# Layer-normalised gated unit, cross-attention and a capacity-limited top-2 mixture of experts

A Trainium2 kernel in raw Bass, and a series of changes to it. Each change is traced through the code, then its result is given.

The kernel works on 800 tokens, as 8 rows of 100. It runs a gated unit, a cross-attention over 361 context positions, and 8 experts that each take 240 token slots. Every engine has its own program, and named semaphores order them: the Sync engine loads the expert weights through four `raw` slots, GPSIMD computes `rstd` and issues the gathers and scatter-adds, and the Tensor engine runs transposes and matmuls into eight PSUM banks. The Scalar and Vector engines empty those banks, the Scalar engine writing the high half of each split operand and the Vector engine the low half. In the expert phase `pe_xeT`, `xe_hi`, `xe_lo`, `pe_hid`, `hid_hi_ready`, `hid_lo_ready` and `pe_y` carry each expert from one engine to the next.

## The inputs

The reference program's inputs, by name, type and shape:

~~~text
x: float32 [8, 100, 256]
ctx_768: float32 [8, 361, 192]
L0_attn_a_logit: float32 [256]
L0_attn_W_dx: float32 [272, 256]
L0_attn_b_dx: float32 [256]
L0_attn_W_x: float32 [272, 256]
L0_attn_b_x: float32 [256]
L0_attn_W_gx: float32 [256, 256]
L0_attn_b_gx: float32 [256]
L0_attn_W_ga: float32 [256, 256]
L0_attn_b_ga: float32 [256]
L0_attn_W_o: float32 [256, 256]
L0_attn_b_o: float32 [256]
L0_xattn_Wq: float32 [256, 256]
L0_xattn_bq: float32 [256]
L0_xattn_Wk: float32 [192, 256]
L0_xattn_bk: float32 [256]
L0_xattn_Wv: float32 [192, 256]
L0_xattn_bv: float32 [256]
L0_xattn_Wo: float32 [256, 256]
L0_xattn_bo: float32 [256]
L0_ffn_Wg: float32 [256, 8]
L0_ffn_bg: float32 [8]
L0_ffn_W1: float32 [8, 256, 1024]
L0_ffn_b1: float32 [8, 1024]
L0_ffn_W2: float32 [8, 1024, 256]
L0_ffn_b2: float32 [8, 256]
~~~

## The kernel

This version passes the check below. Parts that the changes do not touch are left out, as marked.

~~~python
from contextlib import ExitStack
import concourse.bass as bass
import numpy as np
from concourse import mybir
F32 = mybir.dt.float32
F32R = mybir.dt.float32r
BF16 = mybir.dt.bfloat16
U32 = mybir.dt.uint32
ALU = mybir.AluOpType
ACT = mybir.ActivationFunctionType
AX = mybir.AxisListType
B, S, D = 8, 100, 256
C, DC = 361, 192
E, F, TOPK = 8, 1024, 2
PE_DIM = 16
CAP = -(-12 * B * S * TOPK // (10 * E))
HD = 32
EPS = 1e-5
P = 128
KD, KF = D // P, F // P
T = B * S
NG, GB = 2, B // 2
GT = GB * S
NC = 3
CR = -(-C // NC)
CP = NC * CR
CE = C + 1
DA = DC + 1
DB = DA - P
HR = CAP // 2
NH = 2 * E
KB = TOPK * B
OUT_ROWS = T + CAP
NQ = 5
RAW = 4
SCALE = 1.0 / float(np.sqrt(HD))
C_ID = 0
C_LM = C_ID + P
C_ONE = C_LM + S
C_MASK = C_ONE + P
C_EXP = C_MASK + P
C_TOKH = C_EXP + P
C_TOKL = C_TOKH + KB
C_ROW = C_TOKL + KB
C_SPARE = C_ROW + HR
C_ALL = C_SPARE + NH
V_LOGIT, V_BGX, V_BGA, V_BQ, V_BV, V_B1 = 0, 2, 4, 6, 8, 10
V_ALL = V_B1 + E * KF
R_PE, R_WX, R_WDX, R_BO = 0, S, S + D, S + 2 * D
R_ALL = S + 3 * D
L_X, L_DX, L_GX, L_GA, L_O = range(5)
A_WQ, A_WK, A_WV, A_WO = 0, D, D + DA, D + DA + DC
A_ALL = A_WO + D
def layer_kernel(nc, x, consts, vectors, rows, w_lru, w_att, y_turned, y_rows, wg, bg, w1, w2, b2,
                 xn_dram, out):
    with ExitStack() as ctx, ExitStack() as front:
        def sb(name, shape, dt=F32, where=ctx):
            return where.enter_context(nc.sbuf_tensor(name, shape, dt))
        def sem(name):
            return ctx.enter_context(nc.semaphore(name))
        bank = [ctx.enter_context(nc.psum_tensor(f"bank{i}", [P, 512], F32)) for i in range(8)]
# ... lines 62 to 75 left out
        def split_slot(i):
            w1_hi[i] = sb(f"w1_hi{i}", [P, KD, F], F32R)
            w1_lo[i] = sb(f"w1_lo{i}", [P, KD, F], F32R)
            w2_hi[i] = sb(f"w2_hi{i}", [P, KF, D], F32R)
            w2_lo[i] = sb(f"w2_lo{i}", [P, KF, D], F32R)
        split_slot(0)
        def fb(name, shape, dt=F32):
            return sb(name, shape, dt, front)
        rows_sb = fb("rows_sb", [PE_DIM + 2, R_ALL])
# ... lines 85 to 139 left out
        put_idx = sb("put_idx", [HR, NH], U32)
        get_idx = sb("get_idx", [HR, NH], U32)
        xe = sb("xe", [HR, 2, 2, D])
        xeT_hi = [sb(f"xeT_hi{i}", [P, KD, CAP], F32R) for i in range(2)]
        xeT_lo = [sb(f"xeT_lo{i}", [P, KD, CAP], F32R) for i in range(2)]
        hid = sb("hid", [P, KF, CAP])
        hid_hi = [sb(f"hid_hi{i}", [P, KF, CAP], F32R) for i in range(2)]
        hid_lo = [sb(f"hid_lo{i}", [P, KF, CAP], F32R) for i in range(2)]
        y_sb = sb("y_sb", [HR, 2, 2, D])
        ident = cst[:, C_ID:C_ID + P]
        ones = cst[:, C_ONE:C_ONE + P]
        ld_x = [sem(f"ld_x{g}") for g in range(NG)]
        ld_small, ld_rows, ld_lru, ld_att, ld_yT, ld_yr, ld_moe = (
            sem(n) for n in ("ld_small", "ld_rows", "ld_lru", "ld_att", "ld_yT", "ld_yr", "ld_moe"))
        ld_raw = [sem(f"ld_raw{i}") for i in range(RAW)]
        st_xn, st_out = sem("st_xn"), sem("st_out")
        v_chain, a_chain, p_chain = sem("v_chain"), sem("a_chain"), sem("p_chain")
        var_ready, rstd_ready, xn_ready = sem("var_ready"), sem("rstd_ready"), sem("xn_ready")
        nlog_ready, elog_ready, ae_ready, sin_ready = (
            sem(n) for n in ("nlog_ready", "elog_ready", "ae_ready", "sin_ready"))
        pe_tabs, tabs_ready, xt_ready = sem("pe_tabs"), sem("tabs_ready"), sem("xt_ready")
        bvb_ready = sem("bvb_ready")
        pe_turn, turn0_ready, turn1_ready = sem("pe_turn"), sem("turn0_ready"), sem("turn1_ready")
        pe_xh, xh_ready = sem("pe_xh"), sem("xh_ready")
        pe_setup, setup_ready = sem("pe_setup"), sem("setup_ready")
        pe_gate, gate_ready, sq_ready, rt_ready = (
            sem(n) for n in ("pe_gate", "gate_ready", "sq_ready", "rt_ready"))
        gxh_ready, h_ready = sem("gxh_ready"), sem("h_ready")
        pe_x2, x2_ready, xb_ready = sem("pe_x2"), sem("x2_ready"), sem("xb_ready")
        pe_q, q0_ready, q1_ready = sem("pe_q"), sem("q0_ready"), sem("q1_ready")
        pad_ready = sem("pad_ready")
        pe_score, nmax_ready, probs_ready = sem("pe_score"), sem("nmax_ready"), sem("probs_ready")
        pe_pT, pT_ready, pe_z, z_ready = sem("pe_pT"), sem("pT_ready"), sem("pe_z"), sem("z_ready")
        pe_x3, x3_ready = sem("pe_x3"), sem("x3_ready")
        pe_turn3, turn3_ready, pe_logits, lg_ready = (
            sem(n) for n in ("pe_turn3", "turn3_ready", "pe_logits", "lg_ready"))
        dlog_ready, e2_ready = sem("dlog_ready"), sem("e2_ready")
        hot_ready, pe_count, map_ready, pe_map = (
# ... lines 178 to 187 left out
        def tok(g):
            return slice(g * GT, (g + 1) * GT)
        def row_tok(b):
            return slice(b * S, (b + 1) * S)
        def raw_load(eng, u):
            if u >= RAW:
                eng.wait_ge(w_hi, u - RAW + 1)
                eng.wait_ge(w_lo, u - RAW + 1)
            src = (w1 if u % 2 == 0 else w2)[u // 2]
            eng.dma_start(raw[u % RAW][:, :], src).then_inc(ld_raw[u % RAW], 16)
        def split_of(u):
            hi, lo = ((w1_hi, w1_lo), (w2_hi, w2_lo))[u % 2]
            s = (u // 2) % 2
            flat = "p a b -> p (a b)"
            return hi[s][:, :, :].rearrange(flat), lo[s][:, :, :].rearrange(flat)
        @block.sync
        def _(sp):
            sp.dma_start(x_sb[:, 0:GB, :], x[:, 0:GB, :]).then_inc(ld_x[0], 16)
            sp.dma_start(cst[:, :], consts).then_inc(ld_small, 16)
            sp.dma_start(x_sb[:, GB:B, :], x[:, GB:B, :]).then_inc(ld_x[1], 16)
            sp.dma_start(wl[:, L_GX:, :, :], w_lru[:, L_GX:, :, :]).then_inc(ld_lru, 16)
            sp.dma_start(wa[:, :, :], w_att).then_inc(ld_att, 16)
            sp.dma_start(yT[:, :, :], y_turned).then_inc(ld_yT, 16)
            sp.dma_start(yr[:, :, :], y_rows).then_inc(ld_yr, 16)
            sp.dma_start(wg_sb[:, :, :], wg).then_inc(ld_moe, 16)
            sp.dma_start(bg_sb[:, :], bg.to_broadcast([S, E])).then_inc(ld_moe, 16)
            sp.dma_start(b2_sb[:, :, :], b2.unsqueeze(0).to_broadcast([HR, E, D])).then_inc(ld_moe, 16)
            for u in range(RAW):
                raw_load(sp, u)
            sp.wait_ge(ld_moe, 48)
            sp.dma_start(out[T:OUT_ROWS, :].rearrange("(a p) d -> p a d", p=HR),
                         b2_sb[:, 0:2, :]).then_inc(st_out, 16)
            raw_load(sp, RAW)
            raw_load(sp, RAW + 1)
            for g in range(NG):
                bs = slice(g * GB, (g + 1) * GB)
                sp.wait_ge(x3_ready, (g + 1) * GB)
                sp.dma_start(out[tok(g), :].rearrange("(b t) d -> t b d", t=S),
                             x_sb[:, bs, :]).then_inc(st_out, 16)
                sp.wait_ge(xn_ready, 2 * B + (g + 1) * GB)
                sp.dma_start(xn_dram[tok(g), :].rearrange("(b t) d -> t b d", t=S),
                             xn_sb[:, bs, :]).then_inc(st_xn, 16)
            for u in range(RAW + 2, 2 * E):
                raw_load(sp, u)
            sp.wait_ge(st_out, 48)
            sp.wait_ge(st_xn, 32)
        @block.gpsimd
        def _(pool):
            links = [0]
            def link(ins):
                links[0] += 1
                ins.then_inc(p_chain, 1)
                pool.wait_ge(p_chain, links[0])
            def rstd_of(layer, b):
                pool.wait_ge(var_ready, B * layer + b + 1)
                link(pool.tensor_scalar(veps[:, b:b + 1], mv[:, b, 1:2], EPS, None, ALU.add))
                pool.tensor_tensor(rstd[:, b:b + 1], veps[:, b:b + 1], pw[0:S, 0:1], ALU.pow).then_inc(rstd_ready, 1)
            link(pool.memset(pw[:, :], -0.5))
            link(pool.memset(half[:, :], 0.5))
            pool.wait_ge(ld_small, 32)
            pool.tensor_scalar(nlog[:, :], vec[:, V_LOGIT:V_LOGIT + 2], -1.0, 80.0,
                               ALU.mult, ALU.min).then_inc(nlog_ready, 1)
            for b in range(GB + 2):
                rstd_of(0, b)
            pool.wait_ge(ae_ready, 1)
            link(pool.tensor_tensor(s_in[:, :], ae[:, :], ae[:, :], ALU.mult))
            link(pool.tensor_scalar(s_in[:, :], s_in[:, :], -1.0, 1.0, ALU.mult, ALU.add))
            pool.tensor_tensor(s_in[:, :], s_in[:, :], half[:, :], ALU.pow).then_inc(sin_ready, 1)
            for b in range(GB + 2, B):
                rstd_of(0, b)
            pool.memset(probs[:, :, C:CP], 0.0).then_inc(pad_ready, 1)
            pool.wait_ge(tabs_ready, 3)
            for g in range(NG):
                bs = slice(g * GB, (g + 1) * GB)
                pool.wait_ge(xn_ready, (g + 1) * GB)
                pool.tensor_tensor(x_sb[:, bs, :], x_sb[:, bs, :],
                                   dxtab[:, :].unsqueeze(1).to_broadcast([S, GB, D]),
                                   ALU.add).then_inc(xt_ready, 1)
            for g in range(NG):
                for m in range(2):
                    pool.wait_ge(gate_ready, 4 * g + 2 * m + 2)
# ... lines 269 to 271 left out
            for b in range(B):
                rstd_of(1, b)
            for g in range(NG):
                bs = slice(g * GB, (g + 1) * GB)
                pool.wait_ge(xn_ready, B + (g + 1) * GB)
                pool.wait_ge(setup_ready, 5)
                pool.tensor_tensor(x_sb[:, bs, :], x_sb[:, bs, :],
                                   brow[:, :].unsqueeze(1).to_broadcast([S, GB, D]),
                                   ALU.add).then_inc(xb_ready, 1)
            for b in range(B):
                rstd_of(2, b)
            def gather(e):
                if e >= 2:
                    pool.wait_ge(pe_xeT, e - 1)
                for j in range(2):
                    h = 2 * e + j
                    pool.indirect_dma_start(
                        xe[:, e % 2, j, :], None, xn_dram,
                        bass.IndirectOffsetOnAxis(ap=get_idx[:, h:h + 1], axis=0),
                        bounds_check=T - 1, oob_is_err=False).then_inc(got[e % 2], 16)
            def scatter_add(e):
                pool.wait_ge(put, 32 * e) if e else pool.wait_ge(st_out, 48)
                for j in range(2):
                    h = 2 * e + j
                    pool.wait_ge(y_ready, h + 1)
                    pool.indirect_dma_start(
                        out, bass.IndirectOffsetOnAxis(ap=put_idx[:, h:h + 1], axis=0),
                        y_sb[:, e % 2, j, :], None,
                        bounds_check=OUT_ROWS - 1, oob_is_err=True,
                        compute_op=ALU.add).then_inc(put, 16)
# ... lines 302 to 312 left out
        def _(act):
            links = [0]
            def link(ins):
                links[0] += 1
                ins.then_inc(a_chain, 1)
                act.wait_ge(a_chain, links[0])
            def turn_evac(n, src):
                act.wait_ge(pe_turn, 2 * n + 2)
                act.activation(xnT[:, 1, tok(n % 2)], src[:, 0:GT], ACT.Copy).then_inc(turn1_ready, 1)
            def turn_pair_evac(p):
                act.wait_ge(pe_turn3, p + 1)
                act.activation(xnT[:, :, 2 * p * S:2 * (p + 1) * S],
                               bank[2 + p % 2][:, 0:2 * KD * S].rearrange("p (k t) -> p k t", k=KD),
                               ACT.Copy).then_inc(turn3_ready, 1)
            def w_high(u):
                act.wait_ge(ld_raw[u % RAW], 16 * (u // RAW + 1))
                if u >= 4:
                    act.wait_ge(pe_hid if u % 2 == 0 else pe_y,
                                (4 if u % 2 == 0 else 2) * (u // 2 - 1))
                act.activation(split_of(u)[0], raw[u % RAW][:, :], ACT.Copy).then_inc(w_hi, 1)
            act.dma_start(rows_sb[:, :], rows).then_inc(ld_rows, 16)
            act.dma_start(vec[:, :], vectors).then_inc(ld_small, 16)
            act.dma_start(wl[:, 0:L_GX, :, :], w_lru[:, 0:L_GX, :, :]).then_inc(ld_lru, 16)
            act.wait_ge(nlog_ready, 1)
            act.activation(nlog[:, :], nlog[:, :], ACT.Exp).then_inc(elog_ready, 1)
            turn_evac(0, bank[1])
            turn_evac(1, bank[1])
            act.wait_ge(pe_setup, 1)
            act.activation(m_sb[:, :, :], bank[6][:, 0:KD * DA], ACT.Copy)
            act.activation(qb[:, 0:1], bank[6][:, 400:401], ACT.Copy)
            act.activation(qb[0:DB, 1:2], bank[6][0:DB, 401:402], ACT.Copy)
            act.activation(qbs[:, 0:1], bank[6][:, 400:401], ACT.Copy, scale=SCALE)
            act.activation(qbs[0:DB, 1:2], bank[6][0:DB, 401:402], ACT.Copy, scale=SCALE).then_inc(setup_ready, 1)
            act.wait_ge(pe_setup, 2)
            act.activation(wvo[:, 0, :], bank[7][:, 0:D], ACT.Copy).then_inc(setup_ready, 1)
            act.activation(wvo[0:DC - P, 1, :], bank[7][0:DC - P, D:2 * D], ACT.Copy).then_inc(setup_ready, 1)
            act.wait_ge(pe_setup, 3)
            act.activation(brow[:, :], bank[0][0:S, 0:D], ACT.Copy).then_inc(setup_ready, 2)
            for g in range(NG):
                for m in range(2):
                    j = 4 * g + 2 * m
                    act.wait_ge(pe_gate, j + 1)
                    act.activation(ga[:, m, tok(g)], bank[j % 4][:, 0:GT], ACT.Sigmoid,
                                   bias=vec[:, V_BGA + m:V_BGA + m + 1]).then_inc(gate_ready, 1)
                    act.wait_ge(pe_gate, j + 2)
                    act.activation(gx[:, m, tok(g)], bank[(j + 1) % 4][:, 0:GT], ACT.Sigmoid,
                                   bias=vec[:, V_BGX + m:V_BGX + m + 1]).then_inc(gate_ready, 1)
                    act.wait_ge(gate_ready, j + 1)
                    act.activation(rt[:, m, tok(g)], ga[:, m, tok(g)], ACT.Square,
                                   scale=ae[:, m:m + 1]).then_inc(sq_ready, 1)
            for n in range(4):
                act.wait_ge(sq_ready, n + 1)
                act.activation(rt[:, n % 2, tok(n // 2)], rt[:, n % 2, tok(n // 2)], ACT.Sqrt,
                               bias=1.0, scale=-1.0).then_inc(rt_ready, 1)
            w_high(0)
            w_high(1)
            def q_evac(g):
                turn_evac(2 + g, bank[1])
                act.wait_ge(pe_q, 2 * g + 2)
                act.activation(qT[0:DB, 1, tok(g)], bank[3][0:DB, 0:GT], ACT.Identity,
                               bias=qbs[0:DB, 1:2], scale=SCALE).then_inc(q1_ready, 1)
            q_evac(0)
            act.wait_ge(pad_ready, 1)
            for b in range(B):
                act.wait_ge(nmax_ready, b + 1)
                if b >= 2:
                    act.wait_ge(pe_pT, b - 1)
                act.activation(probs[:, b % 2, 0:C], bank[4 + b % 2][0:S, 0:C], ACT.Exp,
                               bias=nmax[:, b:b + 1], accum_out=psums[:, b:b + 1]).then_inc(probs_ready, 1)
                act.wait_ge(pe_pT, b + 1)
                if b >= 2:
                    act.wait_ge(pe_z, b - 1)
                act.activation(pT[:, b % 2, :], bank[6][0:CR, 0:NC * S], ACT.Copy).then_inc(pT_ready, 1)
                act.wait_ge(pe_z, b + 1)
                if b >= 2:
                    act.wait_ge(pe_x3, b - 1)
                act.activation(zT[:, b % 2, 0, :], bank[7][:, 0:S], ACT.Copy)
                act.activation(zT[0:DC - P, b % 2, 1, :], bank[7][0:DC - P, S:2 * S],
                               ACT.Copy).then_inc(z_ready, 1)
                if b == 0:
                    q_evac(1)
                if b >= 4 and b % 2 == 0:
                    turn_pair_evac(b // 2 - 2)
            turn_pair_evac(2)
            turn_pair_evac(3)
            act.wait_ge(dlog_ready, 1)
            act.activation(e2[:, :], dlog[:, :], ACT.Exp).then_inc(e2_ready, 1)
            act.wait_ge(pe_logits, 4)
            w_high(2)
            def xe_high(e):
                act.wait_ge(pe_xeT, e + 1)
                if e >= 2:
                    act.wait_ge(pe_hid, 4 * (e - 1))
                act.activation(xeT_hi[e % 2][:, :, :], bank[6 + e % 2][:, 0:KD * CAP],
                               ACT.Copy).then_inc(xe_hi, 1)
            def hidden(e):
                for f in range(KF):
                    act.wait_ge(pe_hid, 4 * e + f // 2 + 1)
                    if e >= 1:
                        act.wait_ge(hid_lo_ready, 2 * (e - 1) + f // 4 + 1)
                    act.activation(hid[:, f, :], bank[f // 2][:, (f % 2) * CAP:(f % 2 + 1) * CAP],
                                   ACT.Gelu_apprx_tanh,
                                   bias=vec[:, V_B1 + e * KF + f:V_B1 + e * KF + f + 1]).then_inc(hid_ready, 1)
                    if f % 4 == 3:
                        act.wait_ge(hid_ready, KF * e + f + 1)
                        if e >= 2:
                            act.wait_ge(pe_y, 2 * (e - 1))
                        act.activation(hid_hi[e % 2][:, f - 3:f + 1, :], hid[:, f - 3:f + 1, :],
                                       ACT.Copy).then_inc(hid_hi_ready, 1)
            xe_high(0)
            xe_high(1)
            hidden(0)
            for e in range(E):
                if e + 2 < E:
                    xe_high(e + 2)
                if e + 1 < E:
                    w_high(2 * (e + 1) + 1)
                if e + 2 < E:
                    w_high(2 * (e + 2))
                if e + 1 < E:
                    hidden(e + 1)
        @block.tensor
        def _(pe):
            def turn(n, banks):
                g = n % 2
                for b in range(GB):
                    pe.wait_ge(xn_ready, B * (n // 2) + g * GB + b + 1)
                    for k in range(KD):
                        mm = pe.transpose(banks[k][:, row_tok(b)], xn_sb[:, g * GB + b, k * P:(k + 1) * P],
                                          ident[0:S, 0:S])
                        if b == GB - 1:
                            mm.then_inc(pe_turn, 1)
            def lru_mm(dst, w, m, rhs_of):
                for k in range(KD):
                    mm = pe.matmul(dst, wl[:, w, k, m * P:(m + 1) * P], rhs_of(k), start=k == 0, stop=k == KD - 1)
                return mm
            pe.wait_ge(ld_rows, 16)
            for m in range(2):
# ... lines 451 to 457 left out
            def xh_products(g):
                pe.wait_ge(turn0_ready, g + 1)
                pe.wait_ge(turn1_ready, g + 1)
                for m in range(2):
                    lru_mm(bank[2 + 2 * g + m][:, 0:GT], L_X, m, lambda k: xnT[:, k, tok(g)]).then_inc(pe_xh, 1)
# ... lines 463 to 470 left out
            for m, n in ((0, P), (1, DB)):
                for k in range(KD):
                    mm = pe.matmul(bank[6][0:n, 400 + m:401 + m], wa[:, k, A_WK + m * P:A_WK + m * P + n],
                                   vec[:, V_BQ + k:V_BQ + k + 1], start=k == 0, stop=k == KD - 1)
            mm.then_inc(pe_setup, 1)
            pe.wait_ge(tabs_ready, 3)
# ... lines 477 to 482 left out
            for k in range(KD):
                pe.matmul(bank[0][0:S, 0:D], bvb[:, k, :], wa[:, k, A_WO:A_WO + D], start=k == 0, stop=False)
            pe.matmul(bank[0][0:S, 0:D], ones[0:1, 0:S], rows_sb[0:1, R_BO:R_BO + D],
                      start=False, stop=True).then_inc(pe_setup, 1)
            def gate_products(g):
                pe.wait_ge(xh_ready, 2 * g + 2)
                for i, (w, m) in enumerate(((L_GA, 0), (L_GX, 0), (L_GA, 1), (L_GX, 1))):
                    j = 4 * g + i
                    if j == 0:
                        pe.wait_ge(setup_ready, 5)
                    if j >= 4:
                        pe.wait_ge(gate_ready, j - 3)
                    lru_mm(bank[i][:, 0:GT], w, m, lambda k: xh[:, k, tok(g)]).then_inc(pe_gate, 1)
            def dx_products(pair):
                for i in range(2):
                    for k in range(KD):
                        pe.matmul(bank[4 + pair][0:S, i * D:(i + 1) * D], xnT[:, k, row_tok(2 * pair + i)],
                                  wl[:, L_DX, k, :], start=(i == 0 and k == 0), stop=False,
                                  skip_group_check=True)
            def h_products(pair):
                pe.wait_ge(h_ready, 2 * (pair // 2) + 2)
                for i in range(2):
                    for k in range(KD):
                        mm = pe.matmul(bank[4 + pair][0:S, i * D:(i + 1) * D], xh[:, k, row_tok(2 * pair + i)],
                                       wl[:, L_O, k, :], start=False, stop=(i == 1 and k == KD - 1),
                                       skip_group_check=True)
                mm.then_inc(pe_x2, 1)
# ... lines 510 to 516 left out
            def q_products(g):
                pe.wait_ge(turn0_ready, 3 + g)
                pe.wait_ge(turn1_ready, 3 + g)
                if g == 1:
                    pe.wait_ge(q0_ready, 1)
                    pe.wait_ge(q1_ready, 1)
                for m, n in ((0, P), (1, DB)):
                    for k in range(KD):
                        mm = pe.matmul(bank[2 + m][0:n, 0:GT], m_sb[:, k, m * P:m * P + n], xnT[:, k, tok(g)],
                                       start=k == 0, stop=k == KD - 1)
                    mm.then_inc(pe_q, 1)
            def scores(b):
                if b >= 2:
                    pe.wait_ge(probs_ready, b - 1)
                else:
                    pe.wait_ge(x2_ready, 4)
                pe.wait_ge(q0_ready, b // GB + 1)
                pe.wait_ge(q1_ready, b // GB + 1)
                for m, n in ((0, P), (1, DB)):
                    mm = pe.matmul(bank[4 + b % 2][0:S, 0:CE], qT[0:n, m, row_tok(b)],
                                   yT[0:n, m, b * CE:(b + 1) * CE], start=m == 0, stop=m == 1)
                mm.then_inc(pe_score, 1)
            def turn_probs(b):
                pe.wait_ge(probs_ready, b + 1)
                if b >= 1:
                    pe.wait_ge(pT_ready, b)
                for c in range(NC):
                    mm = pe.transpose(bank[6][0:CR, c * S:(c + 1) * S], probs[:, b % 2, c * CR:(c + 1) * CR],
                                      ident[0:S, 0:S])
                mm.then_inc(pe_pT, 1)
            def mix(b):
                pe.wait_ge(pT_ready, b + 1)
                if b >= 1:
                    pe.wait_ge(z_ready, b)
                for m, n in ((0, P), (1, DC - P)):
                    for c in range(NC):
                        mm = pe.matmul(bank[7][0:n, m * S:(m + 1) * S], yr[:, b * NC + c, m * P:m * P + n],
                                       pT[:, b % 2, c * S:(c + 1) * S], start=c == 0, stop=c == NC - 1)
                mm.then_inc(pe_z, 1)
            def project(b):
                pe.wait_ge(z_ready, b + 1)
                if b >= 2:
                    pe.wait_ge(x3_ready, b - 1)
                for m, n in ((0, P), (1, DC - P)):
                    mm = pe.matmul(bank[b % 2][0:S, 0:D], zT[0:n, b % 2, m, :], wvo[0:n, m, :],
                                   start=m == 0, stop=m == 1)
                mm.then_inc(pe_x3, 1)
# ... lines 564 to 576 left out
            def logits(p):
                pe.wait_ge(ld_moe, 48)
                pe.wait_ge(turn3_ready, p + 1)
                for i in range(2):
                    for k in range(KD):
                        c = 2 * KD * S + i * E
                        mm = pe.matmul(bank[2 + p % 2][0:S, c:c + E], xnT[:, k, row_tok(2 * p + i)], wg_sb[:, k, :],
                                       start=k == 0, stop=k == KD - 1)
                mm.then_inc(pe_logits, 1)
# ... lines 586 to 592 left out
            for b in range(B):
# ... lines 594 to 600 left out
                if b >= 1:
                    project(b - 1)
                if b >= 4 and b % 2 == 0:
                    turn3(b // 2 - 2)
                if b >= 5 and b % 2 == 1:
                    logits((b - 5) // 2)
            project(B - 1)
# ... lines 608 to 620 left out
            def split_mm(dst, a, b, first, last):
                pe.matmul(dst, a[0], b[0], start=first, stop=False)
                pe.matmul(dst, a[0], b[1], start=False, stop=False)
                return pe.matmul(dst, a[1], b[0], start=False, stop=last)
            def turn_rows(e):
                pe.wait_ge(got[e % 2], 32 * (e // 2 + 1))
                if e >= 2:
                    pe.wait_ge(xe_lo, e - 1)
                for k in range(KD):
                    for j in range(2):
                        mm = pe.transpose(bank[6 + e % 2][:, k * CAP + j * HR:k * CAP + (j + 1) * HR],
                                          xe[:, e % 2, j, k * P:(k + 1) * P], ident[0:HR, 0:HR])
                mm.then_inc(pe_xeT, 1)
            def up(e):
                pe.wait_ge(xe_lo, e + 1)
                pe.wait_ge(w_lo, 2 * e + 1)
                s = e % 2
                for f in range(KF):
                    if e >= 1 and f % 2 == 0:
                        pe.wait_ge(hid_ready, KF * (e - 1) + f + 2)
                    for k in range(KD):
                        fs = slice(f * P, (f + 1) * P)
                        mm = split_mm(bank[f // 2][:, (f % 2) * CAP:(f % 2 + 1) * CAP],
                                      (w1_hi[s][:, k, fs], w1_lo[s][:, k, fs]),
                                      (xeT_hi[s][:, k, :], xeT_lo[s][:, k, :]), k == 0, k == KD - 1)
                    if f % 2 == 1:
                        mm.then_inc(pe_hid, 1)
            def down(e):
                pe.wait_ge(w_lo, 2 * e + 2)
                s = e % 2
                for j in range(2):
                    if e >= 1:
                        pe.wait_ge(y_ready, 2 * (e - 1) + j + 1)
                    hs = slice(j * HR, (j + 1) * HR)
                    for f in range(KF):
                        if j == 0 and f % 4 == 0:
                            pe.wait_ge(hid_lo_ready, 2 * e + f // 4 + 1)
                        mm = split_mm(bank[4 + j][0:HR, 0:D], (hid_hi[s][:, f, hs], hid_lo[s][:, f, hs]),
                                      (w2_hi[s][:, f, :], w2_lo[s][:, f, :]), f == 0, f == KF - 1)
                    mm.then_inc(pe_y, 1)
            turn_rows(0)
            turn_rows(1)
            up(0)
            for e in range(E):
                if e + 2 < E:
                    turn_rows(e + 2)
                if e + 1 < E:
                    up(e + 1)
                down(e)
        @block.vector
        def _(dve):
            links = [0]
            def link(ins):
                links[0] += 1
                ins.then_inc(v_chain, 1)
                dve.wait_ge(v_chain, links[0])
            def ln_stats(layer, b):
                link(dve.bn_stats(stats[:, b, :], x_sb[:, b, :]))
                dve.bn_aggr(mv[:, b, :], stats[:, b, :]).then_inc(var_ready, 1)
            def ln_scale(layer, b):
                dve.wait_ge(rstd_ready, B * layer + b + 1)
                dve.tensor_scalar(xn_sb[:, b, :], x_sb[:, b, :], mv[:, b, 0:1], rstd[:, b:b + 1],
                                  ALU.subtract, ALU.mult).then_inc(xn_ready, 1)
            def turn_evac(n, src):
                dve.wait_ge(pe_turn, 2 * n + 1)
                dve.tensor_copy(xnT[:, 0, tok(n % 2)], src[:, 0:GT]).then_inc(turn0_ready, 1)
            def w_low(u, parts=1, part=0):
                n = KF * D // parts
                cols = slice(part * n, (part + 1) * n)
                dve.wait_ge(w_hi, u + 1)
                hi, lo = split_of(u)
                ins = dve.tensor_tensor(lo[:, cols], raw[u % RAW][:, cols], hi[:, cols].bitcast(F32), ALU.subtract)
                if part == parts - 1:
                    ins.then_inc(w_lo, 1)
            for b in range(B + 1):
                if b % GB == 0 and b < B:
                    dve.wait_ge(ld_x[b // GB], 16)
                if b < B:
                    ln_stats(0, b)
                if b >= 1:
                    ln_scale(0, b - 1)
                if b == GB + 1:
                    dve.wait_ge(elog_ready, 1)
                    link(dve.tensor_scalar(nlog[:, :], nlog[:, :], 1.0, None, ALU.add))
                    dve.reciprocal(ae[:, :], nlog[:, :]).then_inc(ae_ready, 1)
                    turn_evac(0, bank[0])
            dve.wait_ge(pe_tabs, 1)
            dve.tensor_scalar(dxtab[:, :], bank[7][0:S, D:2 * D], 0.5, None, ALU.mult).then_inc(tabs_ready, 1)
            for k in range(KD):
                ins = dve.tensor_copy(bvb[:, k, :], vec[:, V_BV + k:V_BV + k + 1].to_broadcast([P, S]))
            ins.then_inc(bvb_ready, 1)
            dve.wait_ge(sin_ready, 1)
            for m in range(2):
                dve.tensor_scalar(xtab[:, m, :], bank[7][:, m * S:(m + 1) * S], s_in[:, m:m + 1], None,
                                  ALU.mult).then_inc(tabs_ready, 1)
            dve.wait_ge(tabs_ready, 3)
            for g in range(NG):
                if g == 1:
                    turn_evac(1, bank[0])
# ... lines 720 to 739 left out
            def x2_evac(pair):
                dve.wait_ge(pe_x2, pair + 1)
                dve.wait_ge(xt_ready, pair // 2 + 1)
                xp = x_sb[:, 2 * pair:2 * pair + 2, :].rearrange("p b d -> p (b d)")
                dve.scalar_tensor_tensor(xp, bank[4 + pair][0:S, :], 0.5, xp,
                                         ALU.mult, ALU.add).then_inc(x2_ready, 1)
                dve.wait_ge(x2_ready, pair + 1)
            def q_evac(g):
                dve.wait_ge(pe_q, 2 * g + 1)
                dve.wait_ge(setup_ready, 1)
                dve.tensor_scalar(qT[:, 0, tok(g)], bank[2][:, 0:GT], qb[:, 0:1], SCALE,
                                  ALU.add, ALU.mult).then_inc(q0_ready, 1)
            def row_max(b):
                dve.wait_ge(pe_score, b + 1)
                dve.tensor_reduce(nmax[:, b:b + 1], bank[4 + b % 2][0:S, 0:C], AX.X, ALU.max,
                                  negate=True).then_inc(nmax_ready, 1)
            def x3_evac(b):
                dve.wait_ge(pe_x3, b + 1)
                dve.wait_ge(xb_ready, b // GB + 1)
                link(dve.reciprocal(rsum[:, b:b + 1], psums[:, b:b + 1]))
                dve.scalar_tensor_tensor(x_sb[:, b, :], bank[b % 2][0:S, 0:D], rsum[:, b:b + 1], x_sb[:, b, :],
                                         ALU.mult, ALU.add).then_inc(x3_ready, 1)
                dve.wait_ge(x3_ready, b + 1)
                ln_stats(2, b)
            def best(p):
                pr = slice(2 * p, 2 * p + 2)
                dve.wait_ge(pe_logits, p + 1)
                c = 2 * KD * S
                dve.tensor_tensor(lg[:, pr, :], bank[2 + p % 2][0:S, c:c + 2 * E].rearrange("p (b e) -> p b e", e=E),
                                  bg_sb[:, :].unsqueeze(1).to_broadcast([S, 2, E]), ALU.add).then_inc(lg_ready, 1)
                dve.wait_ge(lg_ready, p + 1)
                dve.max(top[:, 2 * p, :], lg[:, 2 * p, :])
                link(dve.max(top[:, 2 * p + 1, :], lg[:, 2 * p + 1, :]))
                for b in (2 * p, 2 * p + 1):
                    dve.max_index(topi[:, b, :], top[:, b, :], lg[:, b, :])
# ... lines 775 to 798 left out
            for b in range(B):
# ... lines 800 to 807 left out
                if b >= 1:
                    x3_evac(b - 1)
                if b >= 6 and b % 2 == 0:
                    best(b // 2 - 3)
            ln_scale(2, B - 2)
# ... lines 813 to 828 left out
            dve.wait_ge(e2_ready, 1)
            link(dve.tensor_scalar(den[:, :], e2[:, :], 1.0, None, ALU.add))
            link(dve.reciprocal(gate[:, 0:B], den[:, :]))
            link(dve.tensor_tensor(gate[:, B:2 * B], gate[:, 0:B], e2[:, :], ALU.mult))
# ... lines 833 to 845 left out
            dve.tensor_tensor(tokq[:, 1, :], cst[0:S, C_TOKL:C_TOKL + KB], own[:, :], ALU.subtract)
            link(dve.tensor_scalar(ishi[:, :], own[:, :], float(HR), None, ALU.is_ge))
            link(dve.scalar_tensor_tensor(low[:, :], ishi[:, :], -float(HR), own[:, :], ALU.mult, ALU.add))
            dve.tensor_tensor(hotl[:, :, :], low[:, :].unsqueeze(1).to_broadcast([S, HR, KB]), rows_b[:, :, :],
# ... lines 850 to 860 left out
            link(dve.tensor_tensor(slot_tok[:, :], qcol[1], slot_tok[:, :], ALU.add))
            dve.tensor_scalar(get_idx[:, :], slot_tok[:, :], float(T - 1), None, ALU.min).then_inc(idx_ready, 1)
            dve.tensor_copy(put_idx[:, :], slot_tok[:, :]).then_inc(idx_ready, 1)
            link(dve.tensor_copy(slot_gate[:, :], qcol[2]))
            link(dve.tensor_tensor(slot_gate[:, :], qcol[3], slot_gate[:, :], ALU.add))
            dve.tensor_tensor(slot_gate[:, :], qcol[4], slot_gate[:, :], ALU.add)
            def xe_low(e):
                dve.wait_ge(xe_hi, e + 1)
                dve.tensor_tensor(xeT_lo[e % 2][:, :, :], bank[6 + e % 2][:, 0:KD * CAP].rearrange(
                    "p (k r) -> p k r", k=KD), xeT_hi[e % 2][:, :, :].bitcast(F32), ALU.subtract).then_inc(xe_lo, 1)
            def hidden_low(e):
                for n in range(2):
                    fs = slice(4 * n, 4 * n + 4)
                    dve.wait_ge(hid_hi_ready, 2 * e + n + 1)
                    dve.tensor_tensor(hid_lo[e % 2][:, fs, :], hid[:, fs, :], hid_hi[e % 2][:, fs, :].bitcast(F32),
                                      ALU.subtract).then_inc(hid_lo_ready, 1)
            def y_rows_out(e):
                for j in range(2):
                    h = 2 * e + j
                    dve.wait_ge(pe_y, h + 1)
                    if e >= 2 and j == 0:
                        dve.wait_ge(put, 32 * (e - 1))
                    yo = y_sb[:, e % 2, j, :]
                    link(dve.tensor_tensor(yo, bank[4 + j][0:HR, 0:D], b2_sb[:, e, :], ALU.add))
                    dve.tensor_scalar(yo, yo, slot_gate[:, h:h + 1], None, ALU.mult).then_inc(y_ready, 1)
            w_low(2)
            xe_low(0)
            xe_low(1)
            hidden_low(0)
            for e in range(E):
                if e + 2 < E:
                    xe_low(e + 2)
                if e + 1 < E:
                    w_low(2 * (e + 1) + 1)
                if e + 2 < E:
                    w_low(2 * (e + 2))
                if e + 1 < E:
                    hidden_low(e + 1)
                y_rows_out(e)
def position_features():
    at = np.arange(S, dtype=np.float32)[:, None]
    div = np.exp(np.arange(0, PE_DIM, 2, dtype=np.float32) * np.float32(-np.log(10000.0) / PE_DIM))
    pe = np.zeros((S, PE_DIM), np.float32)
    pe[:, 0::2] = np.sin(at * div)
    pe[:, 1::2] = np.cos(at * div)
    return (pe / np.float32(10) / np.float32(10)).T
def constants():
    c = np.zeros((P, C_ALL), np.float32)
    row = np.arange(P)
    c[:, C_ID:C_ID + P] = np.eye(P)
    c[:, C_LM:C_LM + S] = (row[:, None] < np.arange(S)[None]) - 1.0
    c[:, C_ONE:C_ONE + P] = 1.0
    c[:, C_MASK:C_MASK + P] = np.arange(P) % KB != 0
    c[:, C_EXP:C_EXP + P] = np.arange(P) // KB
    token = (np.arange(KB) % B)[None] * S + row[:, None] - T
    c[:, C_TOKH:C_TOKH + KB] = token // 4 * 4
    c[:, C_TOKL:C_TOKL + KB] = token % 4
    c[:, C_ROW:C_ROW + HR] = np.arange(HR)
    c[:, C_SPARE:C_SPARE + NH] = T + row[:, None] + HR * (np.arange(NH) % 2)[None]
    return c
def kernel(**inputs):
    import numpy as _np
# ... lines 923 to 926 left out
    def blocks(w):
        return w.reshape(-1, P, w.shape[-1]).transpose(1, 0, 2)
    def cols(w):
        return w.reshape(-1, P).T
    cat, f32 = _np.concatenate, _np.float32
    w_x, w_dx = v["L0_attn_W_x"], v["L0_attn_W_dx"]
    ctx = v["ctx_768"]
    rows = _np.zeros((PE_DIM + 2, R_ALL), f32)
    rows[:, R_PE:R_PE + S] = cat([position_features(), _np.ones((2, S), f32)])
    rows[:PE_DIM, R_WX:R_WX + D] = w_x[D:]
    rows[PE_DIM, R_WX:R_WX + D] = v["L0_attn_b_x"]
# ... lines 938 to 966 left out
    args = [nc.dram_tensor(n, a.shape, _mybir.dt.from_np(a.dtype), kind="ExternalInput").ap()
            for n, a in arrays.items()]
    xn_dram = nc.dram_tensor("xn_dram", (T, D), _mybir.dt.float32, kind="Internal").ap()
    out = nc.dram_tensor("out_0_dram", (OUT_ROWS, D), _mybir.dt.float32, kind="ExternalOutput").ap()
# ... lines 971 to 974 left out
~~~

## The check

Each version is built for the chip and then run in the instruction-level simulator with its race detector on. The run must end, and the outputs must be finite and agree with the reference within bounds. A version can fail by a data race (a PSUM bank conflict among them), a semaphore race, a deadlock, NaN or inf, wrong values, a read of memory that it has not written, or a refusal by the build. The simulator fills memory that was never written with NaN and refuses most reads of bytes that still belong to an earlier tile.

## Change 1, to the kernel above

~~~diff
--- before.py
+++ after.py
@@ -405,8 +405,10 @@
                     act.wait_ge(pe_hid, 4 * (e - 1))
                 act.activation(xeT_hi[e % 2][:, :, :], bank[6 + e % 2][:, 0:KD * CAP],
                                ACT.Copy).then_inc(xe_hi, 1)
-            def hidden(e):
+            def hidden(e, between=None):
                 for f in range(KF):
+                    if between is not None and f == KF // 2:
+                        xe_high(between)
                     act.wait_ge(pe_hid, 4 * e + f // 2 + 1)
                     if e >= 1:
                         act.wait_ge(hid_lo_ready, 2 * (e - 1) + f // 4 + 1)
@@ -420,8 +422,7 @@
                         act.activation(hid_hi[e % 2][:, f - 3:f + 1, :], hid[:, f - 3:f + 1, :],
                                        ACT.Copy).then_inc(hid_hi_ready, 1)
             xe_high(0)
-            xe_high(1)
-            hidden(0)
+            hidden(0, between=1)
             for e in range(E):
                 if e + 2 < E:
                     xe_high(e + 2)
@@ -631,7 +632,7 @@
                         mm = pe.transpose(bank[6 + e % 2][:, k * CAP + j * HR:k * CAP + (j + 1) * HR],
                                           xe[:, e % 2, j, k * P:(k + 1) * P], ident[0:HR, 0:HR])
                 mm.then_inc(pe_xeT, 1)
-            def up(e):
+            def up(e, between=None):
                 pe.wait_ge(xe_lo, e + 1)
                 pe.wait_ge(w_lo, 2 * e + 1)
                 s = e % 2
~~~

The change moves the Scalar engine's `xe_high(1)` into the middle of `hidden(0)` and gives `up` a parameter `between` that its body does not use. Two things are to be checked: whether the first half of `hidden(0)` can finish while the Vector engine waits in `xe_low(1)` for `xe_hi`, and whether `bank[7]` keeps expert 1's turned rows until `xe_high(1)` and `xe_low(1)` have read them.

For expert 0, `hidden` skips the waits under `e >= 1` and `e >= 2`, so f = 0 to 3 need only `pe_hid` 1 and 2 plus the Scalar engine's own `hid_ready` 4. The Tensor engine's `up(0)` needs `xe_lo` 1 and `w_lo` 1, and has no `hid_ready` wait at e = 0. `xe_lo` 1 comes from `xe_low(0)`, which the Vector engine issues ahead of `xe_low(1)`. While the Vector engine stands at `xe_hi` 2, the first half therefore completes; `xe_high(1)` then needs `pe_xeT` 2, which `turn_rows(1)`, still called before `up(0)`, raises.

Expert 1's rows occupy columns 0 to 479 of `bank[7]`. `up` writes `bank[f // 2]`, banks 0 to 3, and `down` writes banks 4 and 5. `turn_rows(2)` goes to `bank[6]`. The next turn into `bank[7]` is `turn_rows(3)`, which waits for `xe_lo` 2, raised by `xe_low(1)`, which itself waited for `xe_hi` 2. Both reads precede that write, and `xe_high(1)` reads before `xe_low(1)`. The unused `between` in `up` defaults to `None` and adds no instruction.

Verdict: it passes the check.

Result: the version passed the check.

## Change 2, on top of change 1

This one passes the check and is taken as given; a later change starts from it.

~~~diff
--- before.py
+++ after.py
@@ -146,6 +146,7 @@
         hid_hi = [sb(f"hid_hi{i}", [P, KF, CAP], F32R) for i in range(2)]
         hid_lo = [sb(f"hid_lo{i}", [P, KF, CAP], F32R) for i in range(2)]
         y_sb = sb("y_sb", [HR, 2, 2, D])
+        warm = sb("warm", [P, 4])
         ident = cst[:, C_ID:C_ID + P]
         ones = cst[:, C_ONE:C_ONE + P]
         ld_x = [sem(f"ld_x{g}") for g in range(NG)]
@@ -330,11 +331,14 @@
                     act.wait_ge(pe_hid if u % 2 == 0 else pe_y,
                                 (4 if u % 2 == 0 else 2) * (u // 2 - 1))
                 act.activation(split_of(u)[0], raw[u % RAW][:, :], ACT.Copy).then_inc(w_hi, 1)
+            def load_table(i, func):
+                act.activation(warm[:, i:i + 1], ones[:, 0:1], func)
             act.dma_start(rows_sb[:, :], rows).then_inc(ld_rows, 16)
             act.dma_start(vec[:, :], vectors).then_inc(ld_small, 16)
             act.dma_start(wl[:, 0:L_GX, :, :], w_lru[:, 0:L_GX, :, :]).then_inc(ld_lru, 16)
             act.wait_ge(nlog_ready, 1)
             act.activation(nlog[:, :], nlog[:, :], ACT.Exp).then_inc(elog_ready, 1)
+            load_table(0, ACT.Sigmoid)
             turn_evac(0, bank[1])
             turn_evac(1, bank[1])
             act.wait_ge(pe_setup, 1)
@@ -364,6 +368,7 @@
                 act.wait_ge(sq_ready, n + 1)
                 act.activation(rt[:, n % 2, tok(n // 2)], rt[:, n % 2, tok(n // 2)], ACT.Sqrt,
                                bias=1.0, scale=-1.0).then_inc(rt_ready, 1)
+            load_table(1, ACT.Exp)
             w_high(0)
             w_high(1)
             def q_evac(g):
@@ -397,6 +402,7 @@
             turn_pair_evac(3)
             act.wait_ge(dlog_ready, 1)
             act.activation(e2[:, :], dlog[:, :], ACT.Exp).then_inc(e2_ready, 1)
+            load_table(2, ACT.Gelu_apprx_tanh)
             act.wait_ge(pe_logits, 4)
             w_high(2)
             def xe_high(e):
@@ -637,6 +643,8 @@
                 pe.wait_ge(w_lo, 2 * e + 1)
                 s = e % 2
                 for f in range(KF):
+                    if between is not None and f == KF // 2:
+                        turn_rows(between)
                     if e >= 1 and f % 2 == 0:
                         pe.wait_ge(hid_ready, KF * (e - 1) + f + 2)
                     for k in range(KD):
@@ -869,8 +877,10 @@
                 dve.wait_ge(xe_hi, e + 1)
                 dve.tensor_tensor(xeT_lo[e % 2][:, :, :], bank[6 + e % 2][:, 0:KD * CAP].rearrange(
                     "p (k r) -> p k r", k=KD), xeT_hi[e % 2][:, :, :].bitcast(F32), ALU.subtract).then_inc(xe_lo, 1)
-            def hidden_low(e):
+            def hidden_low(e, between=None):
                 for n in range(2):
+                    if between is not None and n == 1:
+                        xe_low(between)
                     fs = slice(4 * n, 4 * n + 4)
                     dve.wait_ge(hid_hi_ready, 2 * e + n + 1)
                     dve.tensor_tensor(hid_lo[e % 2][:, fs, :], hid[:, fs, :], hid_hi[e % 2][:, fs, :].bitcast(F32),
@@ -886,8 +896,7 @@
                     dve.tensor_scalar(yo, yo, slot_gate[:, h:h + 1], None, ALU.mult).then_inc(y_ready, 1)
             w_low(2)
             xe_low(0)
-            xe_low(1)
-            hidden_low(0)
+            hidden_low(0, between=1)
             for e in range(E):
                 if e + 2 < E:
                     xe_low(e + 2)
~~~

## Change 3, to the kernel above

~~~diff
--- before.py
+++ after.py
@@ -247,7 +247,7 @@
             pool.wait_ge(ld_small, 32)
             pool.tensor_scalar(nlog[:, :], vec[:, V_LOGIT:V_LOGIT + 2], -1.0, 80.0,
                                ALU.mult, ALU.min).then_inc(nlog_ready, 1)
-            for b in range(GB + 2):
+            for b in range(GB):
                 rstd_of(0, b)
             pool.wait_ge(ae_ready, 1)
             link(pool.tensor_tensor(s_in[:, :], ae[:, :], ae[:, :], ALU.mult))
~~~

The change ends the GPSIMD engine's first layer-0 loop over `rstd_of` at `GB` instead of `GB + 2`, leaving the later loop as it was. Two things are to be checked: whether the Vector engine can reach the instruction that raises `ae_ready` with the `rstd_ready` counts given before the GPSIMD engine waits for it, and whether all `B` columns of `rstd` are written for layer 0.

`GB` is 4, so the first loop now computes rows 0 to 3 and leaves `rstd_ready` at 4. GPSIMD then stops at `pool.wait_ge(ae_ready, 1)`. On the Vector engine, `ae_ready` is raised by the `reciprocal` under `if b == GB + 1`, in iteration b = 5. In that iteration `ln_stats(0, 5)` and then `ln_scale(0, 4)` come first, and `ln_scale(0, 4)` waits for `rstd_ready` 5. The earlier iterations need counts 1 to 4, which are there.

So the Vector engine stands at 5 with the count at 4. Every further increment of `rstd_ready` comes from `rstd_of` calls that GPSIMD issues after its wait for `ae_ready`, and `ae_ready` is 0 because the `reciprocal` lies behind `ln_scale(0, 4)` in the Vector engine's program. The circle is closed.

For the columns, the later loop still covers only rows 6 and 7, so columns 4 and 5 of `rstd` have no layer-0 writer at all. That second fault is never reached as a read, since the wait for count 5 guards column 4 and stops both engines first.

Verdict: it deadlocks.

Result: the version deadlocked.

~~~text
DeadlockException: Deadlock detected!
simulate(): machine quiescent with 33 timeline(s) still parked — deadlock:
  core 0 I-139: parked on SemWait { wait: SyncWait { sync_type: semaphore, id: 123, ant_name: Some("ae_ready"), wait_mode: sem_ge_imm, wait_value: Some(1), wait_reg: None }, receive_overhead_ns: 35 }
  core 0 I-141: parked on DeviceAcquire { device: Engine { engine: Pool, component: WAIT_STAGE }, role: OTHER, parts: DeviceParts { mask: 65535, mode: 0 } }
  core 0 I-143: parked on DeviceAcquire { device: Engine { engine: Pool, component: WAIT_STAGE }, role: OTHER, parts: DeviceParts { mask: 65535, mode: 0 } }
  core 0 I-145: parked on DeviceAcquire { device: Engine { engine: Pool, component: WAIT_STAGE }, role: OTHER, parts: DeviceParts { mask: 65535, mode: 0 } }
[cut]
~~~

## Change 4, on top of change 2

~~~diff
--- before.py
+++ after.py
@@ -643,8 +643,6 @@
                 pe.wait_ge(w_lo, 2 * e + 1)
                 s = e % 2
                 for f in range(KF):
-                    if between is not None and f == KF // 2:
-                        turn_rows(between)
                     if e >= 1 and f % 2 == 0:
                         pe.wait_ge(hid_ready, KF * (e - 1) + f + 2)
                     for k in range(KD):
@@ -668,8 +666,7 @@
                                       (w2_hi[s][:, f, :], w2_lo[s][:, f, :]), f == 0, f == KF - 1)
                     mm.then_inc(pe_y, 1)
             turn_rows(0)
-            turn_rows(1)
-            up(0)
+            up(0, between=1)
             for e in range(E):
                 if e + 2 < E:
                     turn_rows(e + 2)
~~~

The change takes the `turn_rows(between)` call out of the body of `up` and replaces the calls `turn_rows(1)` and `up(0)` with `up(0, between=1)`. Two things are to be checked: whether `bank[7]` receives expert 1's turned rows before `xe_high(1)` reads it, and whether `pe_xeT` reaches the count that every `xe_high` and `gather` waits for.

The printed body of `up` no longer uses `between`, and the separate call `turn_rows(1)` is gone. The Tensor engine therefore issues `turn_rows(0)`, all of `up(0)`, then `turn_rows(2)` in the loop. `up(0)` needs only `xe_lo` 1 and `w_lo` 1, so it completes; `turn_rows(2)` needs `xe_lo` 1 and `got[0]` at 64, and `gather(2)` itself waits only for `pe_xeT` 1. `turn_rows(2)` writes `bank[6 + e % 2]`, which is `bank[6]`, and raises `pe_xeT` from 1 to 2.

That 2 is what `xe_high(1)` waits for. It then reads `bank[7][:, 0:KD * CAP]`, 480 columns on 128 partitions, though expert 1's rows were never turned into it. What was written to the bank comes from earlier phases: `mix` covers columns 0 to 199, `dx_products(3)` and `h_products(3)` cover columns 0 to 511 on 100 partitions, the products copied to `wvo` cover columns 0 to 255 on 128 partitions and 256 to 511 on 64, and the tables taken from `bank[7][0:S, D:2 * D]` lay on 100 partitions. No printed line shows a write to columns 256 to 479 on partitions 100 to 127, so the read takes in PSUM that was never written.

A second fault lies behind it: seven turns bring `pe_xeT` to 7, while `xe_high(7)` waits for 8. The read by `xe_high(1)` comes long before.

Verdict: it reads memory that it has not written, or goes out of bounds.

Result: the version read memory that it had not written, or went out of bounds.

~~~text
RuntimeError: Attempt to read data for psum tensor bank7 (id: 8) accessed memory that's partially uninitialized
~~~
